# A change to a kernel

A Trainium2 kernel in raw Bass. Each change is traced through the code before it is run; then its result is given, and at the end why.

## The inputs

From the reference program:

~~~python
kernel_name = 'mk_seq_postln_d1_jaxref_r8_bd2d6f'
~~~

The reference program's inputs, by name, type and shape:

~~~text
L0_attn_hidden_states: float32 [32, 256, 128]
L0_attn_Wq: float32 [128, 128]
L0_attn_bq: float32 [128]
L0_attn_Wk: float32 [128, 128]
L0_attn_bk: float32 [128]
L0_attn_Wv: float32 [128, 128]
L0_attn_bv: float32 [128]
L0_attn_Wo: float32 [128, 128]
L0_attn_bo: float32 [128]
L0_attn_memory_keys: float32 [1, 4096, 128]
L0_attn_memory_values: float32 [1, 4096, 128]
L0_attn_memory_age: float32 [1, 4096]
L0_ffn_w1_w: float32 [512, 128]
L0_ffn_w1_s: float32 [512]
L0_ffn_w2_w: float32 [512, 128]
L0_ffn_w2_s: float32 [512]
L0_ffn_h1_w: float32 [512, 512]
L0_ffn_h1_s: float32 [512]
L0_ffn_h2_w: float32 [512, 512]
L0_ffn_h2_s: float32 [512]
L0_ffn_w3_w: float32 [128, 512]
L0_ffn_w3_s: float32 [128]
~~~

## The kernel

This version passes the check below. Parts that the changes do not touch are left out, as marked.

~~~python
from contextlib import ExitStack
import numpy as np
import concourse.bass as bass
from concourse import mybir
FP32 = mybir.dt.float32
FP32R = mybir.dt.float32r
FP16 = mybir.dt.float16
ALU = mybir.AluOpType
ACT = mybir.ActivationFunctionType
AX = mybir.AxisListType
P = 128
TOKENS = 32 * 256
SLOTS = 4096
HID = 512
# ... lines 15 to 17 left out
PAIRS = TOKENS // (2 * P)
SC = 512
STEPS = 2 * SLOTS // SC
PIECE = 1024
PIECES = SLOTS // PIECE
T_LAG = 4
PV_LAG = 6
# ... lines 25 to 214 stand in the diff
                    if valid(before[0], PAIRS):
                        p_high(*before)
                    if valid(f, PAIRS):
# ... lines 218 to 226 stand in the diff
                            nc.vector.reduce_max(row_max[:, tile:tile + 1], part_max[:, tile, :], AX.X).then_inc(row_maxed, 1)
# ... lines 228 to 258 stand in the diff
                        p, pp, s = (f - 1, 1 - par, t - T_LAG) if t >= T_LAG else (f - 2, par, t + 16 - T_LAG)
                        if s % 4 == 0:
                            pe.wait_ge(split, 8 * p + 4 + s // 4 + 1)
                        at_least(pe, pT_ready, u - 1)
                        for c in range(2):
                            for part in range(2):
                                for tile in range(2):
                                    at = (2 * s + c) * P
                                    last = nc.tensor.transpose(
                                        t_ps[:, t % 2, c, (2 * part + tile) * P:(2 * part + tile + 1) * P],
                                        p16[:, pp, tile, part, at:at + P], ident[:, :])
# ... lines 270 to 280 stand in the diff
                        nc.tensor.matmul(out, q_h, k_h, start=True, stop=False)
                        nc.tensor.matmul(out, q_h, k_l, start=False, stop=False)
                        last = nc.tensor.matmul(out, q_l, k_h, start=False, stop=True)
                        if t % 2 == 1:
                            last.then_inc(scored, 1)
                    w = 16 * f + (t - 16 - PV_LAG)
                    if valid(w, 16 * PAIRS):
                        p, pp, s = (f - 1, 1 - par, t - PV_LAG) if t >= PV_LAG else (f - 2, par, t + 16 - PV_LAG)
                        pe.wait_ge(pT_ready, w + 1)
# ... lines 290 to 296 stand in the diff
                                             start=first, stop=False, skip_group_check=True)
                            last = nc.tensor.matmul(o_ps[:, pp, 0:2 * P], v_lo[:, 2 * s + c, :],
# ... lines 299 to 321 stand in the diff
        rden = sb("rden", [P, TOKENS // P], FP32)
        ident = sb("ident2", [P, P], FP32)
        minus_half = sb("minus_half", [P, 4], FP32)
        eps = sb("eps", [P, 4], FP32)
        spare = sb("spare", [P, 2], FP32)
        o_in = sb("o_in", [P, 2, BT], FP32)
        x_in = sb("x_in2", [P, 2, 4, P], FP32)
# ... lines 329 to 338 left out
        x1_hi = sb("x1_hi", [P, BT], FP32R)
        x1_lo = sb("x1_lo", [P, BT], FP32R)
        gate = sb("gate", [P, 2, BT], FP32)
        prod = sb("prod", [P, 2, BT], FP32)
        gelu = sb("gelu", [P, 2, 2, BT], FP32)
        h_hi = sb("h_hi", [P, 3, HC, BT], FP32R)
        h_lo = sb("h_lo", [P, 3, HC, BT], FP32R)
        z2T = sb("z2T", [P, BT], FP32)
        y_out = sb("y_out", [P, 2, 4, P], FP32)
        ring = ctx.enter_context(nc.psum_tensor("ring", [P, 4, BT], FP32))
        y3_ps = ctx.enter_context(nc.psum_tensor("y3_ps", [P, BT], FP32))
# ... lines 350 to 357 stand in the diff
        z1_ready, stats1_ready, moments1_ready, var1_ready, rstd1_ready, x1_ready = map(
            sem, ("z1_ready", "stats1_ready", "moments1_ready", "var1_ready", "rstd1_ready", "x1_ready"))
        x1_transposed, x1T_ready, x1_high, x1_split = map(sem, ("x1_transposed", "x1T_ready", "x1_high", "x1_split"))
        in_done, mid1_done, mid2_done = map(sem, ("in_done", "mid1_done", "mid2_done"))
        gated, prod_ready, prod_high, in_split = map(sem, ("gated", "prod_ready", "prod_high", "in_split"))
        gelu_f = [sem("gelu_f1"), sem("gelu_f2")]
        gelu_h = [sem("gelu_h1"), sem("gelu_h2")]
        gelu_split = [sem("gelu_split1"), sem("gelu_split2")]
        y3_done, z2T_ready, z2_transposed = map(sem, ("y3_done", "z2T_ready", "z2_transposed"))
        stats2_ready, moments2_ready, var2_ready, rstd2_ready, y_ready = map(
            sem, ("stats2_ready", "moments2_ready", "var2_ready", "rstd2_ready", "y_ready"))
# ... lines 369 to 375 stand in the diff
            for i in range(FIRST, 2):
                turn(i, i // 2, i % 2)
            n = (BLOCKS - 4) // 2
            with eng.Fori(1, 1 + n) as half:
                turn(half * 2, half, 0)
                turn(half * 2 + 1, half, 1)
            for i in range(2 + 2 * n, LAST + 1):
                turn(i, i // 2, i % 2)
        block_ctx = ctx.enter_context(nc.Block())
        @block_ctx.sync
        def _(sp):
# ... lines 387 to 406 stand in the diff
                    sp.wait_ge(y_ready, 4 * i)
                    sp.dma_start(out_rows[:, bass.ds(4 * (i - 1), 4), :], y_out[:, 1 - par, :, :]).then_inc(y_stored[1 - par], 16)
                if valid(i + 2, BLOCKS) and valid(i + 4, BLOCKS):
                    sp.wait_ge(o_split, i + 3)
                    sp.wait_ge(xb_ready, i + 3)
                    load(i + 4, par, 0)
# ... lines 413 to 420 left out
            for par in range(2):
                sp.wait_ge(y_stored[par], 16 * BLOCKS // 2)
        @block_ctx.gpsimd
        def _(pool):
# ... lines 425 to 431 left out
            def add_bias(b, b2, par):
                pool.wait_ge(x_loaded[par], 16 * b2 + 16)
                at_least(pool, z1_ready, 4 * b)
                nc.gpsimd.tensor_tensor(xb[:, :, :], x_in[:, par, :, :],
                                        bo_all[:, :].unsqueeze(1).broadcast_to([P, 4, P]), ALU.add).then_inc(xb_ready, 1)
            def inverse_deviation(b, which, moments_ready, var_ready, ready):
                pool.wait_ge(moments_ready, 4 * b + 4)
                nc.gpsimd.tensor_tensor(var_eps[:, which, :], moments[:, which, :, 1], eps[:, :], ALU.add).then_inc(var_ready, 1)
                pool.wait_ge(var_ready, b + 1)
                nc.gpsimd.tensor_tensor(rstd[:, which, :], var_eps[:, which, :], minus_half[:, :], ALU.pow).then_inc(ready, 1)
            def turn(i, i2, par):
                if valid(i + 2, BLOCKS):
                    add_bias(i + 2, i2 + 1, par)
                if valid(i - 1, BLOCKS):
                    inverse_deviation(i - 1, 1, moments2_ready, var2_ready, rstd2_ready)
                if valid(i + 2, BLOCKS):
                    inverse_deviation(i + 2, 0, moments1_ready, var1_ready, rstd1_ready)
# ... lines 449 to 456 stand in the diff
                at_least(act, y_done, b)
                nc.scalar.activation(o_hi[:, :], o_in[:, par, :], ACT.Copy).then_inc(o_high, 1)
            def gates(b):
                for j in range(HC + 1):
                    if j < HC:
                        act.wait_ge(in_done, 8 * b + 2 * j + 1)
                        at_least(act, prod_ready, 4 * b + j - 1)
                        nc.scalar.activation(gate[:, j % 2, :], ring[:, (2 * j) % 4, :], ACT.Silu,
                                             scale=scales[:, j:j + 1]).then_inc(gated, 1)
                    if j >= 1:
# ... lines 467 to 469 left out
                        nc.scalar.activation(h_hi[:, 0, j - 1, :], prod[:, (j - 1) % 2, :], ACT.Copy).then_inc(prod_high, 1)
            def gelus(b, layer, done, used_by):
                col = (1 + layer) * HC
                for j in range(HC):
# ... lines 474 to 479 left out
                    nc.scalar.activation(h_hi[:, layer, j, :], ring[:, j, :], ACT.Gelu,
                                         scale=scales[:, col + j:col + j + 1]).then_inc(gelu_h[layer - 1], 1)
            def turn(i, i2, par):
                if valid(i + 2, BLOCKS):
                    o_high_part(i + 2, i2 + 1, par)
                if valid(i + 1, BLOCKS):
                    gates(i + 1)
                if valid(i, BLOCKS):
                    gelus(i, 2, mid2_done, (y3_done, i))
                if valid(i + 2, BLOCKS):
                    act.wait_ge(x1_transposed, i + 3)
                    nc.scalar.activation(x1T[:, bass.ds((i + 2) * BT, BT)], x1_ps[:, :], ACT.Copy).then_inc(x1T_ready, 1)
                if valid(i + 1, BLOCKS):
                    gelus(i + 1, 1, mid1_done, (mid2_done, 4 * (i + 1)))
            turns(act, turn)
        @block_ctx.vector
        def _(dve):
# ... lines 497 to 504 stand in the diff
                nc.vector.tensor_tensor(o_lo[:, :], o_in[:, par, :], o_hi[:, :].bitcast(FP32), ALU.subtract).then_inc(o_split, 1)
            def products(b):
                for j in range(HC + 1):
                    if j < HC:
                        dve.wait_ge(gated, 4 * b + j + 1)
                        dve.wait_ge(in_done, 8 * b + 2 * j + 2)
# ... lines 511 to 515 left out
                    if j >= 1:
                        dve.wait_ge(prod_high, 4 * b + j)
                        nc.vector.tensor_tensor(h_lo[:, 0, j - 1, :], prod[:, (j - 1) % 2, :],
                                                h_hi[:, 0, j - 1, :].bitcast(FP32), ALU.subtract).then_inc(in_split, 1)
            def gelu_low(b, layer, j):
                dve.wait_ge(gelu_h[layer - 1], 4 * b + j + 1)
# ... lines 522 to 535 left out
            def turn(i, i2, par):
                if valid(i + 2, BLOCKS):
                    o_low_part(i + 2, i2 + 1, par)
                if valid(i + 1, BLOCKS):
                    products(i + 1)
                if valid(i - 1, BLOCKS):
                    dve.wait_ge(z2_transposed, i)
                    moments_of(i - 1, 1, z2_ps, stats2_ready, moments2_ready)
                if valid(i + 2, BLOCKS):
                    dve.wait_ge(y_done, i + 3)
                    dve.wait_ge(xb_ready, i + 3)
                    at_least(dve, x1_ready, 4 * (i + 2))
                    for s in range(4):
                        nc.vector.scalar_tensor_tensor(out=z1[:, s, :], in0=y_ps[:, s, :],
                                                       scalar=rden[:, bass.ds(4 * (i + 2) + s, 1)], in1=xb[:, s, :],
                                                       op0=ALU.mult, op1=ALU.add).then_inc(z1_ready, 1)
                    dve.wait_ge(z1_ready, 4 * (i + 3))
                    moments_of(i + 2, 0, z1, stats1_ready, moments1_ready)
                if valid(i - 1, BLOCKS):
                    at_least(dve, y_stored[1 - par], 16 * (i2 - 1 + par))
                    normalise(i - 1, 1, z2_ps, y_out[:, 1 - par, :, :], rstd2_ready, y_ready)
                if valid(i, BLOCKS):
                    gelu_low(i, 2, 0)
                if valid(i + 2, BLOCKS):
                    at_least(dve, x1_transposed, i + 2)
                    normalise(i + 2, 0, z1, x1, rstd1_ready, x1_ready)
                if valid(i, BLOCKS):
                    for j in range(1, HC):
                        gelu_low(i, 2, j)
                if valid(i + 1, BLOCKS):
                    gelu_low(i + 1, 1, 0)
                if valid(i + 2, BLOCKS):
                    dve.wait_ge(x1T_ready, i + 3)
                    at_least(dve, in_done, 8 * (i + 2))
                    src = x1T[:, bass.ds((i + 2) * BT, BT)]
                    nc.vector.tensor_copy(x1_hi[:, :], src).then_inc(x1_high, 1)
                    dve.wait_ge(x1_high, i + 3)
                    nc.vector.tensor_tensor(x1_lo[:, :], src, x1_hi[:, :].bitcast(FP32), ALU.subtract).then_inc(x1_split, 1)
                if valid(i + 1, BLOCKS):
                    for j in range(1, HC):
                        gelu_low(i + 1, 1, j)
                if valid(i, BLOCKS):
                    dve.wait_ge(y3_done, i + 1)
                    at_least(dve, z2_transposed, i)
                    nc.vector.scalar_tensor_tensor(out=z2T[:, :], in0=y3_ps[:, :], scalar=scales[:, 4 * HC:4 * HC + 1],
                                                   in1=x1T[:, bass.ds(i * BT, BT)], op0=ALU.mult, op1=ALU.add).then_inc(z2T_ready, 1)
            turns(dve, turn)
# ... lines 583 to 599 stand in the diff
                    for j in range(HC):
                        for n, name in enumerate(("w1", "w2")):
                            bank = (2 * j + n) % 4
                            if j < 2:
                                at_least(pe, gelu_h[0], 4 * i + bank + 1)
                            elif n == 0:
                                pe.wait_ge(gated, 4 * b + j - 1)
# ... lines 607 to 613 stand in the diff
                    for s in range(4):
                        last = nc.tensor.transpose(z2_ps[:, s, :], z2T[:, s * P:(s + 1) * P], ident[:, :])
                    last.then_inc(z2_transposed, 1)
# ... lines 617 to 623 stand in the diff
                        nc.tensor.matmul(y_ps[:, s, :], oh, wl, start=False, stop=False)
                        last = nc.tensor.matmul(y_ps[:, s, :], ol, wh, start=False, stop=True)
                    last.then_inc(y_done, 1)
                if valid(i, BLOCKS):
                    pe.wait_ge(gelu_split[0], 4 * i + 4)
                    for j in range(HC):
                        if valid(i + 1, BLOCKS):
# ... lines 631 to 637 stand in the diff
                    for s in range(4):
                        last = nc.tensor.transpose(x1_ps[:, s * P:(s + 1) * P], x1[:, s, :], ident[:, :])
                    last.then_inc(x1_transposed, 1)
                if valid(i + 1, BLOCKS):
                    pe.wait_ge(in_split, 4 * (i + 1) + 4)
                    for j in range(HC):
                        if valid(i, BLOCKS):
# ... lines 645 to 665 stand in the diff
    a = {n: np.asarray(v) for n, v in inputs.items()}
    x = a["L0_attn_hidden_states"].reshape(TOKENS, P)
    lay = np.ascontiguousarray
    arrays = {
        "x": lay(x), "xT": lay(x.T), "wqT": lay(a["L0_attn_Wq"].T), "woT": lay(a["L0_attn_Wo"].T),
        "bq": lay(a["L0_attn_bq"].reshape(P, 1)), "bo": lay(a["L0_attn_bo"]),
# ... lines 672 to 685 left out
~~~

## The check

Each version is built for the chip and then run in the instruction-level simulator with its race detector on. The run must end, and the outputs must be finite and agree with the reference within bounds. A version can fail by a data race, a semaphore race, a deadlock, NaN or inf, wrong values, a read of memory that it has not written, or a refusal by the build. The simulator fills memory that was never written with NaN and refuses most reads of bytes that still belong to an earlier tile.

## Change 1, to the kernel above

~~~diff
--- before.py
+++ after.py
@@ -25,190 +25,180 @@
 BT = 512
 BLOCKS = TOKENS // BT
 HC = HID // P
+W_AT, W_COLS = {}, 0
+for _name, _cols in (("w1", HID), ("w2", HID), ("h1", HC * HID), ("h2", HC * HID), ("w3", HC * P)):
+    W_AT[_name] = W_COLS
+    W_COLS += _cols
 def at_least(eng, sem, value):
     if isinstance(value, int) and value <= 0:
         return
     eng.wait_ge(sem, value)
 def valid(index, end):
     return not isinstance(index, int) or 0 <= index < end
-def attention(nc, xT, wqT, bq, kT, v, q_dram, o_dram, den):
+def attention(nc, xT, wqT, bq, kT, v, weights, o_dram, den, keys, w_raw, low_max):
     ctx = ExitStack()
     with ctx:
         def sb(name, shape, dt):
             return ctx.enter_context(nc.sbuf_tensor(name, shape, dt))
         def sem(name):
             return ctx.enter_context(nc.semaphore(name))
-        k_hi = sb("k_hi", [P, SLOTS], FP32R)
-        k_lo = sb("k_lo", [P, SLOTS], FP32R)
+        k_hi, k_lo = keys[:, 0:SLOTS], keys[:, SLOTS:2 * SLOTS]
         v_hi = sb("v_hi", [P, SLOTS // P, P], FP32R)
         v_lo = sb("v_lo", [P, SLOTS // P, P], FP32R)
         s_buf = sb("s_buf", [P, 2, SLOTS], FP32)
         p16 = sb("p16", [P, 2, 2, 2, SLOTS], FP16)
         pT = sb("pT", [P, 4, 2, 4 * P], FP32R)
         q_buf = sb("q_buf", [P, 2, 2, 2 * P], FP32R)
+        x_in = sb("x_in", [P, 2 * P], FP32)
         o_tmp = sb("o_tmp", [P, 2 * P], FP32)
-        o_sum = sb("o_sum", [P, 2, 2 * P], FP32)
+        o_sum = sb("o_sum", [P, 2 * P], FP32)
         ident = sb("ident", [P, P], FP16)
         wq = sb("wq", [P, P], FP32)
         bq_col = sb("bq_col", [P, 1], FP32)
         part_max = sb("part_max", [P, 2, PIECES], FP32)
         row_max = sb("row_max", [P, 2], FP32)
         bias = sb("bias", [P, 2], FP32)
-        x_in = sb("x_in", [P, 2, BT], FP32)
-        q_f = sb("q_f", [P, 2, BT], FP32)
-        q_hl = sb("q_hl", [P, 2, 2, 2, 2 * P], FP32R)
+        low_parts = sb("low_parts", [P, 4], FP32)
+        k_raw = p16[:, 0, 1, :, :].rearrange("p a n -> p (a n)").bitcast(FP32)
+        v_raw = p16[:, 1, 1, :, :].rearrange("p a n -> p (a n)").bitcast(FP32)
         s_ps = ctx.enter_context(nc.psum_tensor("s_ps", [P, 2, PIECE], FP32))
         t_ps = ctx.enter_context(nc.psum_tensor("t_ps", [P, 2, 2, 4 * P], FP16))
         o_ps = ctx.enter_context(nc.psum_tensor("o_ps", [P, 2, 4 * P], FP32))
-        k_loaded, v_loaded, wq_loaded, bq_loaded = map(sem, ("k_loaded", "v_loaded", "wq_loaded", "bq_loaded"))
-        x_loaded = [sem("x_loaded0"), sem("x_loaded1")]
-        q_stored = [sem("q_stored0"), sem("q_stored1")]
-        q_projected, q_moved, q_high, q_split = map(sem, ("q_projected", "q_moved", "q_high", "q_split"))
-        ident_ready, k_high, k_split, v_split = map(sem, ("ident_ready", "k_high", "k_split", "v_split"))
-        q_loaded = [sem("q_loaded0"), sem("q_loaded1")]
-        scored, max_done, bias_ready, exped, highed, split = map(
-            sem, ("scored", "max_done", "bias_ready", "exped", "highed", "split"))
+        k_loaded = [sem(f"k_loaded{n}") for n in range(PIECES)]
+        v_loaded, wq_loaded, bq_loaded, w_loaded = map(sem, ("v_loaded", "wq_loaded", "bq_loaded", "w_loaded"))
+        x_loaded, q_projected, q_high, q_split = map(sem, ("x_loaded", "q_projected", "q_high", "q_split"))
+        ident_ready, k_high, k_split, v_high, v_split = map(sem, ("ident_ready", "k_high", "k_split", "v_high", "v_split"))
+        scored, bias_ready, exped, highed, split = map(sem, ("scored", "bias_ready", "exped", "highed", "split"))
         scores_moved, row_maxed = sem("scores_moved"), sem("row_maxed")
         transposed, pT_ready, pv_done = map(sem, ("transposed", "pT_ready", "pv_done"))
-        o_half, o_ready = sem("o_half"), sem("o_ready")
-        o_stored = [sem("o_stored0"), sem("o_stored1")]
-        k_raw, v_raw = s_buf[:, 0, :], s_buf[:, 1, :]
+        o_half, o_ready, o_stored = sem("o_half"), sem("o_ready"), sem("o_stored")
+        w_high, w_low, w_maxed, low_found = map(sem, ("w_high", "w_low", "w_maxed", "low_found"))
         v_hi_flat = v_hi[:, :, :].rearrange("p c d -> p (c d)")
         v_lo_flat = v_lo[:, :, :].rearrange("p c d -> p (c d)")
-        def frames(eng, frame, last):
-            frame(0, 0, 0)
-            frame(1, 0, 1)
-            with eng.Fori(1, PAIRS // 2) as half:
-                frame(half * 2, half, 0)
-                frame(half * 2 + 1, half, 1)
-            for f in range(PAIRS, last):
-                frame(f, f // 2, f % 2)
-        def q_blocks(eng, block):
-            with eng.Fori(0, BLOCKS // 2) as half:
-                block(half * 2, half, 0)
-                block(half * 2 + 1, half, 1)
+        def piece(t, n):
+            return t[:, n * PIECE:(n + 1) * PIECE]
+        def frames(eng, frame):
+            frame(0, 0)
+            frame(1, 1)
+            with eng.Fori(1, PAIRS // 2 - 1) as half:
+                frame(half * 2, 0)
+                frame(half * 2 + 1, 1)
+            for f in range(PAIRS - 2, PAIRS + 2):
+                frame(f, f % 2)
+        def unit_bank(par, j):
+            return (par + j + (j >= PIECES)) % 2
         block_ctx = ctx.enter_context(nc.Block())
         @block_ctx.sync
         def _(sp):
+            def load_x(pair):
+                sp.dma_start(x_in[:, :], xT[:, bass.ds(pair * 2 * P, 2 * P)]).then_inc(x_loaded, 16)
+            load_x(0)
             sp.dma_start(wq[:, :], wqT).then_inc(wq_loaded, 16)
-            sp.dma_start(bq_col[:, :], bq).then_inc(bq_loaded, 16)
-            for b in range(2):
-                sp.dma_start(x_in[:, b, :], xT[:, b * BT:(b + 1) * BT]).then_inc(x_loaded[b], 16)
-            sp.dma_start(k_raw, kT).then_inc(k_loaded, 16)
-            sp.dma_start(v_raw, v).then_inc(v_loaded, 16)
-            def store_q(b, b2, par):
-                sp.wait_ge(q_split, b + 1)
-                sp.dma_start(q_dram[:, bass.ds(b * 2, 2), :, :], q_hl[:, par, :, :, :].bitcast(FP32)).then_inc(q_stored[par], 16)
-            def load_x_store_q(b, b2, par):
-                sp.wait_ge(q_projected, b + 1)
-                sp.dma_start(x_in[:, par, :], xT[:, bass.ds(b * BT + 2 * BT, BT)]).then_inc(x_loaded[par], 16)
-                store_q(b, b2, par)
-            with sp.Fori(0, BLOCKS // 2 - 1) as half:
-                load_x_store_q(half * 2, half, 0)
-                load_x_store_q(half * 2 + 1, half, 1)
-            for b in range(BLOCKS - 2, BLOCKS):
-                store_q(b, b // 2, b % 2)
-            for par in range(2):
-                sp.wait_ge(q_stored[par], 16 * BLOCKS // 2)
-            def load_q(pair, par):
-                sp.dma_start(q_buf[:, par, :, :].bitcast(FP32), q_dram[:, pair, :, :]).then_inc(q_loaded[par], 16)
-            load_q(0, 0)
-            def frame(f, f2, par):
-                if valid(f + 1, PAIRS):
-                    at_least(sp, scored, 8 * f)
-                    load_q(f + 1, 1 - par)
+            for n in range(PIECES):
+                sp.dma_start(piece(k_raw, n), piece(kT, n)).then_inc(k_loaded[n], 16)
+                if n == 0:
+                    sp.dma_start(bq_col[:, :], bq).then_inc(bq_loaded, 16)
+            sp.wait_ge(q_projected, 1)
+            load_x(1)
+            sp.dma_start(v_raw.rearrange("p (c d) -> p c d", d=P), v).then_inc(v_loaded, 16)
+            for name, t in weights.items():
+                rows = t.shape[0] // P
+                cols = rows * t.shape[1]
+                sp.dma_start(w_raw[:, W_AT[name]:W_AT[name] + cols].rearrange("p (k n) -> p k n", k=rows),
+                             t.rearrange("(k p) n -> p k n", p=P)).then_inc(w_loaded, 16)
+            def frame(f, par):
+                if valid(f + 2, PAIRS):
+                    sp.wait_ge(q_projected, f + 2)
+                    load_x(f + 2)
                 if valid(f - 2, PAIRS):
                     sp.wait_ge(o_ready, f - 1)
-                    sp.dma_start(o_dram[:, bass.ds((f - 2) * 2 * P, 2 * P)], o_sum[:, par, :]).then_inc(o_stored[par], 16)
-            frame(0, 0, 0)
-            frame(1, 0, 1)
-            with sp.Fori(1, PAIRS // 2 - 1) as half:
-                frame(half * 2, half, 0)
-                frame(half * 2 + 1, half, 1)
-            for f in range(PAIRS - 2, PAIRS + 2):
-                frame(f, f // 2, f % 2)
-            for par in range(2):
-                sp.wait_ge(o_stored[par], 16 * PAIRS // 2)
+                    sp.dma_start(o_dram[:, bass.ds((f - 2) * 2 * P, 2 * P)], o_sum[:, :]).then_inc(o_stored, 16)
+            frames(sp, frame)
+            sp.wait_ge(o_stored, 16 * PAIRS)
         @block_ctx.gpsimd
         def _(pool):
             nc.gpsimd.memset(ident[:, :], 0.0).then_inc(ident_ready, 1)
             pool.wait_ge(ident_ready, 1)
             nc.gpsimd.affine_select(out=ident[:, :], in_=ident[:, :], compare_op=ALU.not_equal, fill=1.0, base=0,
                                     pattern=[[-1, P]], channel_multiplier=1).then_inc(ident_ready, 1)
-            pool.wait_ge(v_loaded, 16)
-            nc.gpsimd.tensor_copy(v_hi_flat, v_raw).then_inc(v_split, 1)
-            pool.wait_ge(v_split, 1)
-            nc.gpsimd.tensor_tensor(v_lo_flat, v_raw, v_hi_flat.bitcast(FP32), ALU.subtract).then_inc(v_split, 1)
+            pool.wait_ge(w_maxed, 4)
+            nc.gpsimd.partition_all_reduce(low_max[:, :], low_parts[:, 3:4], P, bass.bass_isa.ReduceOp.max).then_inc(low_found, 1)
+            pool.wait_ge(low_found, 1)
         @block_ctx.scalar
         def _(act):
+            def q_high_part(p, par):
+                act.wait_ge(q_projected, p + 1)
+                at_least(act, scored, 8 * p - 8)
+                nc.scalar.activation(q_buf[:, par, 0, :], s_ps[:, 1 - par if p is 0 else par, 0:2 * P], ACT.Identity,
+                                     bias=bq_col[:, :]).then_inc(q_high, 1)
             act.wait_ge(bq_loaded, 16)
-            def q_move(b, b2, par):
-                act.wait_ge(q_projected, b + 1)
-                if par == 0:
-                    act.wait_ge(q_split, b2 * 2)
-                nc.scalar.activation(q_f[:, par, :], o_ps[:, par, :], ACT.Identity, bias=bq_col[:, :]).then_inc(q_moved, 1)
-            q_move_first = [True]
-            for b in range(2):
-                act.wait_ge(q_projected, b + 1)
-                nc.scalar.activation(q_f[:, b, :], o_ps[:, b, :], ACT.Identity, bias=bq_col[:, :]).then_inc(q_moved, 1)
-            act.wait_ge(k_loaded, 16)
-            nc.scalar.activation(k_hi[:, :], k_raw, ACT.Copy).then_inc(k_high, 1)
-            with act.Fori(1, BLOCKS // 2) as half:
-                q_move(half * 2, half, 0)
-                q_move(half * 2 + 1, half, 1)
-            def exp_half(p, tile, half, par):
+            q_high_part(0, 0)
+            for n in range(PIECES):
+                act.wait_ge(k_loaded[n], 16)
+                nc.scalar.activation(piece(k_hi, n), piece(k_raw, n), ACT.Copy).then_inc(k_high, 1)
+            def exp_half(p, tile, half):
                 act.wait_ge(bias_ready, 2 * p + tile + 1)
                 s = s_buf[:, tile, half * SLOTS // 2:(half + 1) * SLOTS // 2]
                 nc.scalar.activation(s, s, ACT.Exp, bias=bias[:, tile:tile + 1], scale=SCALE,
                                      accum_out=den[:, bass.ds(4 * p + 2 * tile + half, 1)]).then_inc(exped, 1)
-            def frame(f, f2, par):
+            def frame(f, par):
                 for t in range(STEPS):
                     u = 16 * f + (t - 16 - T_LAG)
                     if valid(u, 16 * PAIRS):
                         act.wait_ge(transposed, u + 1)
                         at_least(act, pv_done, u - 3)
                         nc.scalar.activation(pT[:, t % 4, :, :], t_ps[:, t % 2, :, :], ACT.Copy).then_inc(pT_ready, 1)
+                    if t == 8 and valid(f + 1, PAIRS):
+                        q_high_part(f + 1, 1 - par)
                     if t in (0, 2) and valid(f - 1, PAIRS):
-                        exp_half(f - 1, 1, t // 2, par)
+                        exp_half(f - 1, 1, t // 2)
                     if t in (8, 10) and valid(f, PAIRS):
-                        exp_half(f, 0, (t - 8) // 2, par)
+                        exp_half(f, 0, (t - 8) // 2)
+                    if f is 0 and t == 10:
+                        act.wait_ge(v_loaded, 16)
+                        nc.scalar.activation(v_hi_flat, v_raw, ACT.Copy).then_inc(v_high, 1)
                     if t == PV_LAG and valid(f - 2, PAIRS):
                         act.wait_ge(pv_done, 16 * f - 16)
                         at_least(act, o_ready, f - 2)
                         nc.scalar.activation(o_tmp[:, :], o_ps[:, par, 2 * P:], ACT.Copy).then_inc(o_half, 1)
-            frames(act, frame, PAIRS + 2)
+            frames(act, frame)
         @block_ctx.vector
         def _(dve):
-            def q_parts(b, b2, par, wait_store):
-                dve.wait_ge(q_moved, b + 1)
-                if wait_store:
-                    dve.wait_ge(q_stored[par], 16 * b2)
-                hi = q_hl[:, par, :, 0, :]
-                lo = q_hl[:, par, :, 1, :]
-                src = q_f[:, par, :].rearrange("p (a t) -> p a t", a=2)
-                nc.vector.tensor_copy(hi, src).then_inc(q_high, 1)
-                dve.wait_ge(q_high, b + 1)
-                nc.vector.tensor_tensor(lo, src, hi.bitcast(FP32), ALU.subtract).then_inc(q_split, 1)
-            for b in range(2):
-                q_parts(b, 0, b, False)
-            with dve.Fori(1, BLOCKS // 2) as half:
-                q_parts(half * 2, half, 0, True)
-                q_parts(half * 2 + 1, half, 1, True)
-            dve.wait_ge(k_high, 1)
-            nc.vector.tensor_tensor(k_lo[:, :], k_raw, k_hi[:, :].bitcast(FP32), ALU.subtract).then_inc(k_split, 1)
-            dve.wait_ge(k_split, 1)
+            def q_low_part(p, par):
+                dve.wait_ge(q_high, p + 1)
+                nc.vector.scalar_tensor_tensor(out=q_buf[:, par, 1, :], in0=s_ps[:, 1 - par if p is 0 else par, 0:2 * P],
+                                               scalar=bq_col[:, :], in1=q_buf[:, par, 0, :].bitcast(FP32),
+                                               op0=ALU.add, op1=ALU.subtract).then_inc(q_split, 1)
+            q_low_part(0, 0)
+            for n in range(PIECES):
+                dve.wait_ge(k_high, n + 1)
+                nc.vector.tensor_tensor(piece(k_lo, n), piece(k_raw, n), piece(k_hi, n).bitcast(FP32), ALU.subtract).then_inc(k_split, 1)
             def p_high(p, tile, k, par):
                 dve.wait_ge(exped, 4 * p + 2 * tile + k // 2 + 1)
                 if tile == 0 and k == 0:
                     at_least(dve, transposed, 16 * p - 16)
-                nc.vector.tensor_copy(p16[:, par, tile, 0, k * PIECE:(k + 1) * PIECE],
-                                      s_buf[:, tile, k * PIECE:(k + 1) * PIECE]).then_inc(highed, 1)
+                nc.vector.tensor_copy(piece(p16[:, par, tile, 0, :], k), piece(s_buf[:, tile, :], k)).then_inc(highed, 1)
             def p_low(p, tile, k, par):
                 dve.wait_ge(highed, 8 * p + 4 * tile + k + 1)
-                nc.vector.tensor_tensor(p16[:, par, tile, 1, k * PIECE:(k + 1) * PIECE],
-                                        s_buf[:, tile, k * PIECE:(k + 1) * PIECE],
-                                        p16[:, par, tile, 0, k * PIECE:(k + 1) * PIECE], ALU.subtract).then_inc(split, 1)
-            def frame(f, f2, par):
+                nc.vector.tensor_tensor(piece(p16[:, par, tile, 1, :], k), piece(s_buf[:, tile, :], k),
+                                        piece(p16[:, par, tile, 0, :], k), ALU.subtract).then_inc(split, 1)
+            def find_low_weights():
+                dve.wait_ge(w_loaded, 16 * len(weights))
+                dve.wait_ge(scored, 8 * PAIRS)
+                nc.vector.tensor_copy(keys[:, 0:W_COLS], w_raw[:, :]).then_inc(w_high, 1)
+                dve.wait_ge(w_high, 1)
+                room = 2 * SLOTS - W_COLS
+                for n, at in enumerate(range(0, W_COLS, room)):
+                    cols = min(room, W_COLS - at)
+                    left = keys[:, W_COLS:W_COLS + cols]
+                    at_least(dve, w_maxed, n)
+                    nc.vector.tensor_tensor(left, w_raw[:, at:at + cols], keys[:, at:at + cols].bitcast(FP32),
+                                            ALU.subtract).then_inc(w_low, 1)
+                    dve.wait_ge(w_low, n + 1)
+                    nc.vector.reduce_max(low_parts[:, n:n + 1], left.bitcast(FP32), AX.X, apply_absolute_value=True).then_inc(w_maxed, 1)
+                dve.wait_ge(w_maxed, 3)
+                nc.vector.reduce_max(low_parts[:, 3:4], low_parts[:, 0:3], AX.X).then_inc(w_maxed, 1)
+            def frame(f, par):
                 for j in range(2 * PIECES):
                     tile, k = divmod(j, PIECES)
                     before = (f - 1, 1, k, 1 - par) if tile == 0 else (f, 0, k, par)
@@ -218,9 +208,7 @@
                         dve.wait_ge(scored, 8 * f + j + 1)
                         if k == 0:
                             at_least(dve, split, 8 * f - 4 + 4 * tile)
-                            if f is 0 and tile == 1:
-                                dve.wait_ge(v_split, 2)
-                        nc.vector.tensor_scalar(s_buf[:, tile, k * PIECE:(k + 1) * PIECE], s_ps[:, j % 2, :], 1.0, None,
+                        nc.vector.tensor_scalar(piece(s_buf[:, tile, :], k), s_ps[:, unit_bank(par, j), :], 1.0, None,
                                                 ALU.mult, ALU.max, accum_out=part_max[:, tile, k:k + 1]).then_inc(scores_moved, 1)
                         if k == PIECES - 1:
                             dve.wait_ge(scores_moved, 8 * f + j + 1)
@@ -228,31 +216,33 @@
                             dve.wait_ge(row_maxed, 2 * f + tile + 1)
                             nc.vector.tensor_scalar(bias[:, tile:tile + 1], row_max[:, tile:tile + 1], -SCALE, LIFT,
                                                     ALU.mult, ALU.add).then_inc(bias_ready, 1)
+                    if j == PIECES and valid(f + 1, PAIRS):
+                        q_low_part(f + 1, 1 - par)
                     if valid(before[0], PAIRS):
                         p_low(*before)
+                    if f is 0 and j >= PIECES:
+                        dve.wait_ge(v_high, 1)
+                        nc.vector.tensor_tensor(piece(v_lo_flat, k), piece(v_raw, k), piece(v_hi_flat, k).bitcast(FP32),
+                                                ALU.subtract).then_inc(v_split, 1)
                     if j == 4 and valid(f - 2, PAIRS):
                         dve.wait_ge(o_half, f - 1)
-                        at_least(dve, o_stored[par], 16 * (f2 - 1))
-                        nc.vector.tensor_tensor(o_sum[:, par, :], o_ps[:, par, 0:2 * P], o_tmp[:, :], ALU.add).then_inc(o_ready, 1)
-            frames(dve, frame, PAIRS + 2)
+                        at_least(dve, o_stored, 16 * (f - 2))
+                        nc.vector.tensor_tensor(o_sum[:, :], o_ps[:, par, 0:2 * P], o_tmp[:, :], ALU.add).then_inc(o_ready, 1)
+                if f is PAIRS:
+                    find_low_weights()
+            frames(dve, frame)
         @block_ctx.tensor
         def _(pe):
+            def q_project(p, bank):
+                pe.wait_ge(x_loaded, 16 * (p + 1))
+                nc.tensor.matmul(s_ps[:, bank, 0:2 * P], wq[:, :], x_in[:, :], start=True, stop=True).then_inc(q_projected, 1)
             pe.wait_ge(wq_loaded, 16)
-            def q_project(b, b2, par, wait_moved):
-                pe.wait_ge(x_loaded[par], 16 * b2 + 16)
-                if wait_moved:
-                    pe.wait_ge(q_moved, b - 1)
-                nc.tensor.matmul(o_ps[:, par, :], wq[:, :], x_in[:, par, :], start=True, stop=True).then_inc(q_projected, 1)
-            for b in range(2):
-                q_project(b, 0, b, False)
-            with pe.Fori(1, BLOCKS // 2) as half:
-                q_project(half * 2, half, 0, True)
-                q_project(half * 2 + 1, half, 1, True)
-            pe.wait_ge(k_split, 1)
-            pe.wait_ge(k_high, 1)
-            pe.wait_ge(ident_ready, 2)
-            pe.wait_ge(q_moved, BLOCKS)
-            def frame(f, f2, par):
+            q_project(0, 1)
+            def frame(f, par):
+                if f is 0:
+                    pe.wait_ge(q_split, 1)
+                if f is 1:
+                    pe.wait_ge(ident_ready, 2)
                 for t in range(STEPS):
                     u = 16 * f + (t - 16 - T_LAG)
                     if valid(u, 16 * PAIRS):
@@ -270,11 +260,20 @@
                         last.then_inc(transposed, 1)
                     if valid(f, PAIRS):
                         tile, c = divmod(t, STEPS // 2)
-                        if t == 0:
-                            pe.wait_ge(q_loaded[par], 16 * f2 + 16)
+                        j = t // 2
+                        if t == STEPS // 2 and valid(f + 1, PAIRS):
+                            at_least(pe, scores_moved, 8 * f + 3)
+                            q_project(f + 1, par)
                         if t % 2 == 0:
-                            at_least(pe, scores_moved, 8 * f + t // 2 - 1)
-                        out = s_ps[:, (t // 2) % 2, (t % 2) * SC:(t % 2 + 1) * SC]
+                            if j == PIECES + 1 and valid(f + 1, PAIRS):
+                                pe.wait_ge(q_split, f + 2)
+                            elif j == PIECES + 1:
+                                pe.wait_ge(scores_moved, 8 * f + 4)
+                            else:
+                                at_least(pe, scores_moved, 8 * f + j - 1 + (j == PIECES))
+                            if f is 0 and tile == 0:
+                                pe.wait_ge(k_split, j + 1)
+                        out = s_ps[:, unit_bank(par, j), (t % 2) * SC:(t % 2 + 1) * SC]
                         q_h = q_buf[:, par, 0, tile * P:(tile + 1) * P]
                         q_l = q_buf[:, par, 1, tile * P:(tile + 1) * P]
                         k_h, k_l = k_hi[:, c * SC:(c + 1) * SC], k_lo[:, c * SC:(c + 1) * SC]
@@ -290,7 +289,7 @@
                         if s == 0:
                             at_least(pe, o_ready, p - 1)
                             if f is 1:
-                                pe.wait_ge(v_split, 2)
+                                pe.wait_ge(v_split, PIECES)
                         for c in range(2):
                             first, final = s == 0 and c == 0, s == STEPS - 1 and c == 1
                             nc.tensor.matmul(o_ps[:, pp, :], v_hi[:, 2 * s + c, :], pT[:, (t - PV_LAG) % 4, c, :],
@@ -299,23 +298,19 @@
                                                     pT[:, (t - PV_LAG) % 4, c, 0:2 * P],
                                                     start=False, stop=final, skip_group_check=True)
                         last.then_inc(pv_done, 1)
-            frames(pe, frame, PAIRS + 2)
-def ffn(nc, x_rows, woT, bo, w_in, w_mid, w_out, s_in, s_mid, s_out, o_dram, den, out_rows):
+            frames(pe, frame)
+def ffn(nc, x_rows, woT, bo, scale_cols, o_dram, den, keys, w_raw, low_max, out_rows):
     ctx = ExitStack()
     with ctx:
         def sb(name, shape, dt):
             return ctx.enter_context(nc.sbuf_tensor(name, shape, dt))
         def sem(name):
             return ctx.enter_context(nc.semaphore(name))
-        OFF = {}
-        at = 0
-        for name, n in (("wo", P), ("w1", HID), ("w2", HID), ("h1", HC * HID), ("h2", HC * HID), ("w3", HC * P)):
-            OFF[name] = at
-            at += n
-        WCOLS = at
-        w_raw = sb("w_raw", [P, WCOLS], FP32)
-        w_hi = sb("w_hi", [P, WCOLS], FP32R)
-        w_lo = sb("w_lo", [P, WCOLS], FP32R)
+        w_hi = keys[:, 0:W_COLS]
+        w_lo = sb("w_lo", [P, W_COLS], FP32R)
+        wo_raw = sb("wo_raw", [P, P], FP32)
+        wo_hi = sb("wo_hi", [P, P], FP32R)
+        wo_lo = sb("wo_lo", [P, P], FP32R)
         scales = sb("scales", [P, 4 * HC + 1], FP32)
         bo_all = sb("bo_all", [P, P], FP32)
         den_sum = sb("den_sum", [P, TOKENS // P], FP32)
@@ -350,8 +345,9 @@
         y_ps = ctx.enter_context(nc.psum_tensor("y_ps", [P, 4, P], FP32))
         x1_ps = ctx.enter_context(nc.psum_tensor("x1_ps", [P, BT], FP32))
         z2_ps = ctx.enter_context(nc.psum_tensor("z2_ps", [P, 4, P], FP32))
-        w_loaded, small_loaded = sem("w_loaded"), sem("small_loaded")
-        w_high, w_split, rden_ready, const_ready = map(sem, ("w_high", "w_split", "rden_ready", "const_ready"))
+        wo_loaded, small_loaded = sem("wo_loaded"), sem("small_loaded")
+        wo_high, wo_split, w_split, rden_ready, const_ready = map(
+            sem, ("wo_high", "wo_split", "w_split", "rden_ready", "const_ready"))
         o_loaded = [sem("oo_loaded0"), sem("oo_loaded1")]
         x_loaded = [sem("xx_loaded0"), sem("xx_loaded1")]
         o_high, o_split, xb_ready, y_done = map(sem, ("o_high", "o_split", "xb_ready", "y_done"))
@@ -369,7 +365,7 @@
         waited = sem("waited")
         y_stored = [sem("y_stored0"), sem("y_stored1")]
         def weight(t, name, k, j, width=HID):
-            o = OFF[name] + k * width + j * P
+            o = W_AT[name] + k * width + j * P
             return t[:, o:o + P]
         FIRST, LAST = -2, BLOCKS
         def turns(eng, turn):
@@ -387,20 +383,11 @@
             def load(b, par, b2):
                 sp.dma_start(o_in[:, par, :], o_dram[:, bass.ds(b * BT, BT)]).then_inc(o_loaded[par], 16)
                 sp.dma_start(x_in[:, par, :, :], x_rows[:, bass.ds(b * 4, 4), :]).then_inc(x_loaded[par], 16)
-            sp.dma_start(w_raw[:, OFF["wo"]:OFF["wo"] + P], woT).then_inc(w_loaded, 16)
-            sp.dma_start(w_raw[:, OFF["w1"]:OFF["w1"] + HID], w_in[0]).then_inc(w_loaded, 16)
-            sp.dma_start(w_raw[:, OFF["w2"]:OFF["w2"] + HID], w_in[1]).then_inc(w_loaded, 16)
+            sp.dma_start(wo_raw[:, :], woT).then_inc(wo_loaded, 16)
             load(0, 0, 0)
             load(1, 1, 0)
-            for n, t in enumerate((w_mid[0], w_mid[1], w_out)):
-                o = OFF[("h1", "h2", "w3")[n]]
-                wide = t.shape[1]
-                cols = HC * wide
-                sp.dma_start(w_raw[:, o:o + cols].rearrange("p (k n) -> p k n", k=HC),
-                             t.rearrange("(k p) n -> p k n", p=P)).then_inc(w_loaded, 16)
-            for n, t in enumerate((s_in[0], s_in[1], s_mid[0], s_mid[1])):
-                sp.dma_start(scales[:, n * HC:(n + 1) * HC], t).then_inc(small_loaded, 16)
-            sp.dma_start(scales[:, 4 * HC:4 * HC + 1], s_out).then_inc(small_loaded, 16)
+            for n, t in enumerate(scale_cols):
+                sp.dma_start(scales[:, n * HC:n * HC + t.shape[1]], t).then_inc(small_loaded, 16)
             sp.dma_start(bo_all[:, :], bo.partition_broadcast(P)).then_inc(small_loaded, 16)
             def turn(i, i2, par):
                 if valid(i - 1, BLOCKS):
@@ -449,8 +436,8 @@
             turns(pool, turn)
         @block_ctx.scalar
         def _(act):
-            act.wait_ge(w_loaded, 6 * 16)
-            nc.scalar.activation(w_hi[:, :], w_raw[:, :], ACT.Copy).then_inc(w_high, 1)
+            act.wait_ge(wo_loaded, 16)
+            nc.scalar.activation(wo_hi[:, :], wo_raw[:, :], ACT.Copy).then_inc(wo_high, 1)
             act.wait_ge(small_loaded, 6 * 16)
             def o_high_part(b, b2, par):
                 act.wait_ge(o_loaded[par], 16 * b2 + 16)
@@ -497,8 +484,13 @@
             nc.vector.tensor_tensor(den_sum[:, :], den[:, 0::2], den[:, 1::2], ALU.add).then_inc(rden_ready, 1)
             dve.wait_ge(rden_ready, 1)
             nc.vector.reciprocal(rden[:, :], den_sum[:, :]).then_inc(rden_ready, 1)
-            dve.wait_ge(w_high, 1)
-            nc.vector.tensor_tensor(w_lo[:, :], w_raw[:, :], w_hi[:, :].bitcast(FP32), ALU.subtract).then_inc(w_split, 1)
+            dve.wait_ge(wo_high, 1)
+            nc.vector.tensor_tensor(wo_lo[:, :], wo_raw[:, :], wo_hi[:, :].bitcast(FP32), ALU.subtract).then_inc(wo_split, 1)
+            low = dve.value_load(low_max[0:1, 0:1].bitcast(mybir.dt.int32))
+            with dve.If(low > 0):
+                nc.vector.tensor_tensor(w_lo[:, :], w_raw[:, :], w_hi.bitcast(FP32), ALU.subtract).then_inc(w_split, 1)
+            with dve.Else():
+                nc.vector.memset(spare[:, 0:1], 0.0).then_inc(w_split, 1)
             dve.wait_ge(rden_ready, 2)
             def o_low_part(b, b2, par):
                 dve.wait_ge(o_high, b + 1)
@@ -583,17 +575,20 @@
         @block_ctx.tensor
         def _(pe):
             pe.wait_ge(w_split, 1)
+            pe.wait_ge(wo_split, 1)
             pe.wait_ge(const_ready, 4)
-            def split_products(out, pairs, sem_done):
+            def split_products(out, pairs, sem_done, low_weights):
                 for n, (wh, wl, hh, hl) in enumerate(pairs):
+                    final = n == len(pairs) - 1
                     nc.tensor.matmul(out, wh, hh, start=n == 0, stop=False)
-                    nc.tensor.matmul(out, wh, hl, start=False, stop=False)
-                    last = nc.tensor.matmul(out, wl, hh, start=False, stop=n == len(pairs) - 1)
+                    last = nc.tensor.matmul(out, wh, hl, start=False, stop=final and not low_weights)
+                    if low_weights:
+                        last = nc.tensor.matmul(out, wl, hh, start=False, stop=final)
                 last.then_inc(sem_done, 1)
-            def layer(b, out, name, j, src, sem_done, width=HID):
+            def layer(out, name, j, src, sem_done, low_weights, width=HID):
                 split_products(out, [(weight(w_hi, name, k, j, width), weight(w_lo, name, k, j, width),
-                                      h_hi[:, src, k, :], h_lo[:, src, k, :]) for k in range(HC)], sem_done)
-            def turn(i, i2, par):
+                                      h_hi[:, src, k, :], h_lo[:, src, k, :]) for k in range(HC)], sem_done, low_weights)
+            def turn(i, i2, par, low_weights):
                 if valid(i + 1, BLOCKS):
                     b = i + 1
                     pe.wait_ge(x1_split, b + 1)
@@ -607,7 +602,7 @@
                             else:
                                 pe.wait_ge(prod_ready, 4 * b + j - 1)
                             split_products(ring[:, bank, :], [(weight(w_hi, name, 0, j), weight(w_lo, name, 0, j),
-                                                               x1_hi[:, :], x1_lo[:, :])], in_done)
+                                                               x1_hi[:, :], x1_lo[:, :])], in_done, low_weights)
                 if valid(i - 1, BLOCKS):
                     pe.wait_ge(z2T_ready, i)
                     at_least(pe, y_ready, 4 * (i - 1))
@@ -617,7 +612,7 @@
                 if valid(i + 2, BLOCKS):
                     pe.wait_ge(o_split, i + 3)
                     at_least(pe, z1_ready, 4 * (i + 2))
-                    wh, wl = w_hi[:, 0:P], w_lo[:, 0:P]
+                    wh, wl = wo_hi[:, :], wo_lo[:, :]
                     for s in range(4):
                         oh, ol = o_hi[:, s * P:(s + 1) * P], o_lo[:, s * P:(s + 1) * P]
                         nc.tensor.matmul(y_ps[:, s, :], oh, wh, start=True, stop=False)
@@ -631,7 +626,7 @@
                             pe.wait_ge(prod_ready, 4 * (i + 1) + 3 + j // 2)
                         else:
                             pe.wait_ge(gelu_h[0], 4 * i + j + 1)
-                        layer(i, ring[:, j, :], "h2", j, 1, mid2_done)
+                        layer(ring[:, j, :], "h2", j, 1, mid2_done, low_weights)
                 if valid(i + 2, BLOCKS):
                     pe.wait_ge(x1_ready, 4 * (i + 3))
                     at_least(pe, x1T_ready, i + 2)
@@ -645,21 +640,30 @@
                             pe.wait_ge(gelu_h[1], 4 * i + j + 1)
                         else:
                             pe.wait_ge(prod_ready, 4 * (i + 1) + 3 + j // 2)
-                        layer(i + 1, ring[:, j, :], "h1", j, 0, mid1_done)
+                        layer(ring[:, j, :], "h1", j, 0, mid1_done, low_weights)
                 if valid(i, BLOCKS):
                     pe.wait_ge(gelu_split[1], 4 * i + 4)
                     at_least(pe, z2T_ready, i)
-                    layer(i, y3_ps[:, :], "w3", 0, 2, y3_done, P)
-            turns(pe, turn)
-_OUTS = [((32, 256, P), "float32")]
+                    layer(y3_ps[:, :], "w3", 0, 2, y3_done, low_weights, P)
+            low = pe.value_load(low_max[0:1, 0:1].bitcast(mybir.dt.int32))
+            with pe.If(low > 0):
+                turns(pe, lambda i, i2, par: turn(i, i2, par, True))
+            with pe.Else():
+                turns(pe, lambda i, i2, par: turn(i, i2, par, False))
 def program(nc, t, out):
-    q_dram = nc.dram_tensor("q_scratch", (P, PAIRS, 2, 2 * P), FP32).ap()
     o_dram = nc.dram_tensor("o_scratch", (P, TOKENS), FP32).ap()
-    with nc.sbuf_tensor("den", [P, 2 * TOKENS // P], FP32) as den:
-        attention(nc, t["xT"], t["wqT"], t["bq"], t["kT"], t["v"].rearrange("(c p) d -> p c d", p=P), q_dram, o_dram, den)
+    with (
+        nc.sbuf_tensor("den", [P, 2 * TOKENS // P], FP32) as den,
+        nc.sbuf_tensor("keys", [P, 2 * SLOTS], FP32R) as keys,
+        nc.sbuf_tensor("w_raw", [P, W_COLS], FP32) as w_raw,
+        nc.sbuf_tensor("low_max", [P, 1], FP32) as low_max,
+    ):
+        weights = {"w1": t["w1T"], "w2": t["w2T"], "h1": t["h1T"], "h2": t["h2T"], "w3": t["w3T"]}
+        attention(nc, t["xT"], t["wqT"], t["bq"], t["kT"], t["v"].rearrange("(c p) d -> p c d", p=P), weights,
+                  o_dram, den, keys, w_raw, low_max)
         rows = "(t p) d -> p t d"
-        ffn(nc, t["x"].rearrange(rows, p=P), t["woT"], t["bo"], (t["w1T"], t["w2T"]), (t["h1T"], t["h2T"]), t["w3T"],
-            (t["s1"], t["s2"]), (t["s_h1"], t["s_h2"]), t["s3"], o_dram, den, out.rearrange(rows, p=P))
+        ffn(nc, t["x"].rearrange(rows, p=P), t["woT"], t["bo"], (t["s1"], t["s2"], t["s_h1"], t["s_h2"], t["s3"]),
+            o_dram, den, keys, w_raw, low_max, out.rearrange(rows, p=P))
 def kernel(**inputs):
     import concourse.bacc as bacc
     from concourse.bass_utils import run_bass_kernel_spmd
~~~

### Trace

1. Hunks in order.
- Helpers and `attention` set-up: `W_AT`/`W_COLS`; k_hi/k_lo become slices of `keys`; raw k and v live in p16; single `x_in`, `o_sum`; q scratch in DRAM removed; semaphores renamed.
- Sync: piecewise k loads, x loads per pair, weights into `w_raw`.
- Pool: v split removed, `partition_all_reduce` added.
- Scalar: `q_high_part`, k and v high copies.
- Vector: `q_low_part`, k_lo pieces, v_lo pieces, `find_low_weights`.
- Score moves: bank index now `unit_bank(par, j)`.
- Tensor: `q_project` into `s_ps` in mid-frame, new waits, v_split count 4.
- `ffn`: w_hi inside `keys`, separate wo tensors, `If(low > 0)` for w_lo and for the matmul turns.
- `program`: outer tensors den, keys, w_raw, low_max.

2. Space in attention, bytes per partition. W_COLS = 512+512+2048+2048+512 = 5632. den 512, keys 32768, w_raw 22528, low_max 4: 55812. v_hi and v_lo 32768: 88580. s_buf 32768: 121348. p16 65536: 186884. pT 16384: 203268. q_buf 4096: 207364. x_in, o_tmp, o_sum 3072: 210436. ident 256, wq 512: 211204. Small ones (4+32+8+8+16) 68: 211272. Against about 208 KiB usable it fits by about 1,400 bytes, even with each small tensor padded to 32 bytes. For `ffn`, the w_raw/w_hi/w_lo set of 69120 becomes 32768+22528+22528+1536 = 79360; some tensors are left out, so that total cannot be formed.

3. Does raw k in p16 get overwritten early? k_raw is p16[:, 0, 1], 2*4096*2 = 16384 bytes, which is 4096 fp32. Frame 0 writes only `(f, 0, k, par)`, that is p16[:, 0, 0]. Frame 1 writes p16[:, 0, 1], after `scored` values that PE reached only past `pe.wait_ge(k_split, j + 1)` for j up to 3. v_raw is p16[:, 1, 1], first overwritten in frame 2; the v_lo pieces finish in frame 0 and PE waits `v_split, PIECES` in frame 1. Both overlays hold.

4. Start-up. `q_project(0, 1)` writes s_ps bank pair 1. `q_high_part(0, 0)` waits q_projected 1 and reads index `1 - par if p is 0 else par` = 1. `q_low_part(0, 0)` reads 1 as well. PE waits q_split 1, then k_split 1 at j=0. The first projection is consistent.

5. Score halves in frame 0, par 0. `unit_bank`: j=0..3 gives 0,1,0,1; j=4..7 gives 1,0,1,0. Frame 1, par 1: j=0..3 gives 1,0,1,0; j=4..7 gives 0,1,0,1. Across the middle, j=3 and j=4 share a half, so half `par` is the one free for the projection. At t=8 of frame 0, PE runs `at_least(pe, scores_moved, 8 * f + 3)` = 3 (half 0 of j=2 has been read), then `q_project(f + 1, par)` = q_project(1, 0), which writes half 0. It then waits scores_moved 4 and writes j=4 into half 1. At j=5 it waits `q_split, f + 2` = 2 before half 0 is rewritten. All waits fit a projection in half 0.

6. Which half do the consumers read for p=1? The calls are `q_high_part(f + 1, 1 - par)` and `q_low_part(f + 1, 1 - par)`, so inside them p=1, par=1. `p is 0` is false, and the expression gives `par` = 1. The projection is in half 0; both readers use half 1. The halves disagree.

7. Is that a mistake of naming only, for instance a `par` taken from the frame? No: the inner `par` is the parameter and also selects `q_buf[:, par, 0, :]`, which PE reads in frame 1 as q_buf[:, 1]. So the parameter must be 1, and s_ps[:, 1, 0:256] is really read. For p=2, from frame 1 (par 1), the projection goes to half 1 while readers get par 0, half 0. The mismatch repeats in every frame that projects, including the Fori body, where `p is 0` is false too.

8. Ordering of the ACT read in frame 0. ACT waits `q_projected, 2`; `at_least(act, scored, 8 * p - 8)` is 0 and is skipped. The PE write of j=4, `out = s_ps[:, unit_bank(par, j), ...]` = s_ps[:, 1, 0:512] at t=8, follows q_project on PE and waits only for scores_moved 4. Nothing makes PE wait for q_high 2 before it, and nothing makes ACT wait for scored 5. The bytes s_ps[:, 1, 0:256] are therefore written by PE and read by ACT unordered. Each half is 1024 fp32, two PSUM banks, and both accesses fall in its first bank. The Trainium skill's PSUM page states that a TensorE write and a ScalarE read of one bank and quadrant at once is a collision. Also, DVE's move of j=3 may still read half 1 when ACT starts, since q_projected 2 needs only scores_moved 3; that move includes this same first bank.

9. Does DVE close it? DVE waits `scored, 5` for j=4, moves, then runs q_low_part(1, 1), which waits q_high 2. So the DVE read follows the j=4 write, but ACT's read has no such wait. q_split 2 gates j=5 onward, after j=4 was issued. The race stays open.

10. Could a hang precede it? Frame 0 ACT at t=8 needs q_projected 2. PE gets there with scores_moved 3, and x_loaded 32 comes from load_x(1) after q_projected 1. DVE's j=4 needs q_high 2, given by ACT before its exp at t=8. DVE then waits v_high, given by ACT at t=10 after bias_ready 1 from j=3. No cycle.

11. Remaining places, briefly. x_in reload waits q_projected, which means the matmul has completed. `o_sum` single buffer: DVE waits o_stored 16*(f-2). find_low_weights: room = 8192-5632 = 2560, slices at 0, 2560, 5120, so w_maxed reaches 3, then 4, matching `pool.wait_ge(w_maxed, 4)`. Its write over `keys` waits scored 256, the end of all score matmuls. w_loaded is 5 loads, 80, waited in full. The new DVE operation takes one PSUM tensor and one SBUF tensor, which is legal.

12. Ranking. The half mismatch is met in frame 0. Its unordered PE write against the ACT read of s_ps[:, 1, 0:256] exists on every schedule, because no semaphore chain joins them. The wrong q values (scores in place of the projection) would also spoil the output, but only later. The expected first report is a data race on PSUM in `s_ps`; wrong values are the second possibility should the detector see no overlap.

Verdict before the run: it fails with a data race (chance of passing: 3 in 100).

### Result

The version failed with a data race.

~~~text
PsumBankConflict: PSUM bank conflict (core 0): Activation READ(s_ps) and the earlier DVE READ(s_ps) both use PSUM bank 2, partitions 0-31, and nothing orders them: the earlier instruction is DVE instruction #9 and engine Activation is only synchronized with DVE instructions through #8.
Prior Instruction I-712 : DVE TensorScalarPtr wait:S[scored]>=4 out=[dt.float32@s_buf_set+3072:[[8192, 128], [1, 1024]], dt.float32@part_max_set+3:[[8, 128], [1, 1]]] in=[dt.float32@s_ps_set+1024:[[2048, 128], [1, 1024]], 1] op0=AluOpType.mult reverse0=False op1=AluOpType.max reverse1=False apply_transpose=False is_tensor_scalar_addr=False is_scalar_tensor_tensor=False is_tensor_tensor_scan=False negate_second_output=False  update:S[scores_moved]++1
Current Instruction I-153 : ACT Activation wait:S[q_projected]>=2 out=[dt.float32r@q_buf_set+512:[[1024, 128], [1, 256]]] in=[dt.float32@s_ps_set+1024:[[2048, 128], [1, 256]], dt.float32@bq_col_set:[[1, 128], [1, 1]], 1, 0] func=ActivationFunctionType.Identity  update:S[q_high]++1
~~~

## Trying a fix

Steps 6 to 8 found it. I-153, waiting for `q_projected` 2, reads `s_ps` from 1024, half 1, bank 2; I-712 is the DVE move of j=3, `scored` 4, in that half. The projection lies in half 0, so both readers must always take half `1 - par`.

~~~diff
--- before.py
+++ after.py
@@ -130,5 +130,5 @@
                 act.wait_ge(q_projected, p + 1)
                 at_least(act, scored, 8 * p - 8)
-                nc.scalar.activation(q_buf[:, par, 0, :], s_ps[:, 1 - par if p is 0 else par, 0:2 * P], ACT.Identity,
+                nc.scalar.activation(q_buf[:, par, 0, :], s_ps[:, 1 - par, 0:2 * P], ACT.Identity,
                                      bias=bq_col[:, :]).then_inc(q_high, 1)
             act.wait_ge(bq_loaded, 16)
@@ -167,5 +167,5 @@
             def q_low_part(p, par):
                 dve.wait_ge(q_high, p + 1)
-                nc.vector.scalar_tensor_tensor(out=q_buf[:, par, 1, :], in0=s_ps[:, 1 - par if p is 0 else par, 0:2 * P],
+                nc.vector.scalar_tensor_tensor(out=q_buf[:, par, 1, :], in0=s_ps[:, 1 - par, 0:2 * P],
                                                scalar=bq_col[:, :], in1=q_buf[:, par, 0, :].bitcast(FP32),
                                                op0=ALU.add, op1=ALU.subtract).then_inc(q_split, 1)
~~~

Both readers now take the half that `q_project(f + 1, par)` wrote. Its last score, j=2, was moved before the projection (`scores_moved` 8f+3), and j=5 reuses it only after `q_split` f+2, which follows both reads. No count and no space changes. The risk left is a second fault hidden so far, in `find_low_weights`, the pool reduction or the `ffn` branches, whose left-out lines and space total cannot be checked. Chance of passing: 88 in 100.

The patched version passed the check.

The pass confirms that both readers now take the half that `q_project` wrote, with every printed wait kept, and that the forecast's possible second fault in `find_low_weights`, the pool reduction or `ffn` does not show in the check; the patched version was not run on a chip. The patch cures the fault and gives up no overlap and no part of the change. The two edits ran together, so neither is proven alone.

## Why change 1 failed

The deciding rule is the message's own: two engines that use one PSUM bank on the same partitions need an order, even when both only read. The Trainium skill's PSUM page agrees and counts a ScalarE read with a VectorE read as a collision, so a chip is exposed.

Before the change the projection used `o_ps`, PE waited `q_moved` for all blocks before its first frame, and only DVE read `s_ps`.

The trace in hindsight. Step 6 decided it, by evaluating the index inside the callee with p=1 and par=1; step 7 showed that the parameter cannot be anything else.

Step 8 led with the PE write of j=4 against the ACT read, and named the reported pair second: "DVE's move of j=3 may still read half 1 when ACT starts". The run shows that second pair. The PE pair follows from the printed waits, and the wrong queries that step 12 ranks second follow from the indices, but the run shows neither. The patched version has none of these, since each reader takes the projected half, which PE writes again only after `q_split`.

The pass also bears out step 10 on the hang. The `ffn` space sum that step 2 left open fits as well, since the patched version builds and differs in the two indices only.

To carry over. When a double-buffered projection is moved into halves shared with another stream, evaluate producer and consumer indices with the parity each callee actually receives, for the start-up call and for the first call inside a frame. Then check that the waits order the consumer after every other engine's earlier use, read or write, of the banks it really touches, and that the next such use is ordered after the consumer.
